# A change to a kernel

A Trainium2 kernel in Tile for eight cores. Each change is traced through the code before it is run; then its result is given, and at the end why.

## The inputs

From the reference program:

~~~python
kernel_name = 'mk_adj_preln_d4_adj_r2_b3a1ae'
~~~

The reference program's inputs, by name, type and shape, before any split over the cores:

~~~text
x: bfloat16 [16, 512, 64]
adj: bfloat16 [16, 512, 512]
L0_gnn_weight: bfloat16 [4, 1, 64, 64]
L0_gnn_bias: bfloat16 [1, 1, 64]
L1_gnn_enc_w: bfloat16 [64, 128]
L1_gnn_enc_b: bfloat16 [128]
L1_gnn_a1_wv: bfloat16 [128, 128]
L1_gnn_a1_bv: bfloat16 [128]
L1_gnn_a1_wk: bfloat16 [128, 128]
L1_gnn_a1_bk: bfloat16 [128]
L1_gnn_a1_wq: bfloat16 [128, 128]
L1_gnn_a1_bq: bfloat16 [128]
L1_gnn_a2_wv: bfloat16 [128, 128]
L1_gnn_a2_bv: bfloat16 [128]
L1_gnn_a2_wk: bfloat16 [128, 128]
L1_gnn_a2_bk: bfloat16 [128]
L1_gnn_a2_wq: bfloat16 [128, 128]
L1_gnn_a2_bq: bfloat16 [128]
L1_gnn_m_w1: bfloat16 [256, 128]
L1_gnn_m_b1: bfloat16 [128]
L1_gnn_m_w2: bfloat16 [128, 128]
L1_gnn_m_b2: bfloat16 [128]
L1_gnn_m_w3: bfloat16 [128, 64]
L1_gnn_m_b3: bfloat16 [64]
L2_gnn_kernel: bfloat16 [64, 64]
~~~

## The kernel

This version passes the check below.

~~~python
from concourse import mybir
F32 = mybir.dt.float32
BF16 = mybir.dt.bfloat16
I32 = mybir.dt.int32
ACT = mybir.ActivationFunctionType
ALU = mybir.AluOpType
AX = mybir.AxisListType
NB = 2
T = 4
C = 64
NEG = 9000000000000000.0
EPS = 1e-05
BIG = 3.0e38
SAFE_LO, SAFE_HI = 1.0e-30, 1.0e30
def input_shard_spec():
    cores = ("core_a", "core_b", "hbm")
    return {"x": (cores, None, None), "adj": (cores, None, None)}
def kernel(tc, ins, outs):
    nc = tc.nc
    import concourse.bass as bass
    from contextlib import ExitStack
    out = outs[0]
    V, A, G, PE = nc.vector, nc.scalar, nc.gpsimd, nc.tensor
    with ExitStack() as ctx:
        const = ctx.enter_context(tc.sbuf_pool(name="const", bufs=1))
        work = ctx.enter_context(tc.sbuf_pool(name="work", bufs=2))
        deep = ctx.enter_context(tc.sbuf_pool(name="deep", bufs=8))
        ps_s = ctx.enter_context(tc.psum_pool(name="ps_s", bufs=4))
        ps_g = ctx.enter_context(tc.psum_pool(name="ps_g", bufs=4))
        def psS():
            return ps_s.tile([128, 512], F32, name="ps")
        def psG():
            return ps_g.tile([128, 512], F32, name="pg")
        x0 = const.tile([128, NB, T, C], BF16, name="x0")
        adj_t = const.tile([128, NB, T, 512], BF16, name="adj")
        adj = [adj_t[:, b] for b in range(NB)]
        h1_t = const.tile([128, NB, 512], BF16, name="h1")
        x1b_t = const.tile([128, NB, T, C], F32, name="x1b")
        x2_t = const.tile([128, NB, T, C], F32, name="x2")
        nc.sync.dma_start(out=x0[:], in_=ins["x"].rearrange("b (p t) c -> p b t c", t=T))
        for b in range(NB):
            src = ins["adj"][b].rearrange("(p t) m -> p t m", t=T)
            nc.sync.dma_start(out=adj[b][:, 0:2, :], in_=src[:, 0:2, :])
            if b == 0:
                w0 = const.tile([C + 1, 4, C], BF16, name="w0")
                nc.sync.dma_start(out=w0[0:C], in_=ins["L0_gnn_weight"].rearrange("k o c d -> c (k o) d"))
            nc.scalar.dma_start(out=adj[b][:, 2:4, :], in_=src[:, 2:4, :])
        dma = nc.sync.dma_start
        head = ExitStack()
        ENG = mybir.EngineType
        head.enter_context(tc.manual_schedule(engines={ENG.PE, ENG.Activation, ENG.DVE, ENG.Pool}))
        ident = const.tile([128, 128], BF16, name="ident")
        V.memset(ident[:], 0.0)
        V.memset(w0[C:C + 1], 0.0)
        dma(out=w0[C:C + 1, 0, :], in_=ins["L0_gnn_bias"][0])
        G.affine_select(
            out=ident[:], in_=ident[:], compare_op=ALU.not_equal, fill=1.0, base=0,
            pattern=[[-1, 128]], channel_multiplier=1,
        )
        ones = const.tile([128, 512], BF16, name="ones")
        V.memset(ones[:], 1.0)
        nhalf = const.tile([128, T], F32, name="nhalf")
        V.memset(nhalf[:], -0.5)
        eps = const.tile([128, 1], F32, name="eps")
        V.memset(eps[:], EPS)
        encw = const.tile([C + 1, 128], BF16, name="encw")
        dma(out=encw[0:C, :], in_=ins["L1_gnn_enc_w"][:, :])
        dma(out=encw[C:C + 1, :], in_=ins["L1_gnn_enc_b"][:].unsqueeze(0))
        def wload(name, src, rows, cols):
            w = const.tile([128, cols], BF16, name=name)
            dma(out=w[0:rows, :], in_=src)
            return w
        att_w = []
        bcol = const.tile([128, 8], BF16, name="bcol")
        bv = const.tile([128, 2, 128], BF16, name="bv")
        V.memset(bv[:], 0.0)
        for i, l in enumerate(("a1", "a2")):
            dma(out=bcol[:, 2 * i:2 * i + 1], in_=ins[f"L1_gnn_{l}_bq"][:].unsqueeze(1))
            dma(out=bcol[:, 2 * i + 1:2 * i + 2], in_=ins[f"L1_gnn_{l}_bk"][:].unsqueeze(1))
            wq = wload(f"wq{l}", ins[f"L1_gnn_{l}_wq"][:, :], 128, 128)
            wk = wload(f"wk{l}", ins[f"L1_gnn_{l}_wk"][:, :], 128, 128)
            wv = wload(f"wv{l}", ins[f"L1_gnn_{l}_wv"][:, :], 128, 128)
            dma(out=bv[0:1, i, :], in_=ins[f"L1_gnn_{l}_bv"][:].unsqueeze(0))
            att_w.append((wq, wk, wv))
        dma(out=bcol[:, 4:5], in_=ins["L1_gnn_m_b1"][:].unsqueeze(1))
        dma(out=bcol[:, 5:6], in_=ins["L1_gnn_m_b2"][:].unsqueeze(1))
        m1 = const.tile([128, 2, 128], BF16, name="m1")
        dma(out=m1[:], in_=ins["L1_gnn_m_w1"].rearrange("(a k) d -> k a d", a=2))
        m2 = wload("m2", ins["L1_gnn_m_w2"][:, :], 128, 128)
        m3 = wload("m3", ins["L1_gnn_m_w3"][:, :], 128, C)
        b3 = const.tile([128, 1, C], BF16, name="b3")
        dma(out=b3[:, 0, :], in_=ins["L1_gnn_m_b3"][:].unsqueeze(0).broadcast_to([128, C]))
        l2w = const.tile([C + 1, C], BF16, name="l2w")
        V.memset(l2w[C:C + 1, :], 0.0)
        dma(out=l2w[0:C, :], in_=ins["L2_gnn_kernel"][:, :])
        warm = const.tile([128, 1], F32, name="warm")
        A.activation(out=warm[:], in_=eps[:], func=ACT.Sqrt)
        def bc(col, n=C):
            return col.unsqueeze(2).broadcast_to([col.shape[0], col.shape[1], n])
        combos = ([(3, -4)], [(2, 2), (3, 12)], [(1, -1), (2, -4), (3, -9)], [(0, 1), (1, 1), (2, 1), (3, 1)])
        mult = {1: ident}
        for f in (-4, 2, 12, -1, -9):
            mult[f] = const.tile([C + 1, C + 1], BF16, name=f"ident_{f}".replace("-", "m"))
            V.tensor_scalar(out=mult[f][:], in0=ident[0:C + 1, 0:C + 1], scalar1=float(f), scalar2=None, op0=ALU.mult)
        v0 = const.tile([C + 1, 4, C], BF16, name="v0")
        bcolf = const.tile([128, 6], F32, name="bcolf")
        def stats(x, n, name):
            st = work.tile([128, n, 6], F32, name=f"st{name}")
            mv = work.tile([128, n, 2], F32, name=f"mv{name}")
            for t in range(n):
                V.bn_stats(out=st[:, t, :], in_=x[t])
            for t in range(n):
                V.bn_aggr(out=mv[:, t, :], in_=st[:, t, :])
            return mv
        def inv_sqrt(src, n, name, bias=0.0):
            o = work.tile([128, n], F32, name=f"sd{name}")
            i = work.tile([128, n], F32, name=f"isd{name}")
            A.activation(out=o[:], in_=src, func=ACT.Sqrt, bias=bias)
            V.reciprocal(i[:], o[:])
            return i
        st = [dict() for _ in range(NB + 1)]
        kept = {}
        def fixed(name, shape, dt):
            if name not in kept:
                kept[name] = const.tile(shape, dt, name=name)
            return kept[name]
        hp0, hp1, hp2 = ([const.tile([128, T, C + 1], BF16, name=f"hp{i}_{b}") for b in range(NB)] for i in range(3))
        for b in range(NB):
            V.memset(hp0[b][:, :, C:C + 1], 1.0)
            V.memset(hp1[b][:, :, C:C + 1], 1.0)
            V.memset(hp2[b][:, :, C:C + 1], 0.0)
        def ln0_stats(b):
            st[b]["st0"] = s0 = work.tile([128, T, 6], F32, name="st0")
            for t in range(T):
                V.bn_stats(out=s0[:, t, :], in_=x0[:, b, t, :])
        def ln0_aggr(b):
            S = st[b]
            S["mv0"] = mv = work.tile([128, T, 2], F32, name="mv0")
            for t in range(T):
                V.bn_aggr(out=mv[:, t, :], in_=S["st0"][:, t, :])
            S["sd0"] = sd = work.tile([128, T], F32, name="sd0")
            A.activation(out=sd[:], in_=mv[:, :, 1], func=ACT.Sqrt, bias=eps[:])
        def ln0_center(b):
            S = st[b]
            S["xc0"] = xc = work.tile([128, T, C], F32, name="xc0")
            V.tensor_tensor(out=xc[:], in0=x0[:, b], in1=bc(S["mv0"][:, :, 0]), op=ALU.subtract)
        def ln0_scale(b):
            S = st[b]
            rstd = work.tile([128, T], F32, name="rstd0")
            V.reciprocal(rstd[:], S["sd0"][:])
            V.scalar_tensor_tensor(out=hp0[b][:, :, 0:C], in0=S["xc0"][:], scalar=0.0, in1=bc(rstd[:]), op0=ALU.max, op1=ALU.mult)
        def gt_half(b, half):
            GT = st[b]["GT"]
            av = adj[b][:].rearrange("p t (q s) -> p t s q", s=T)
            pt = psS()
            ptv = pt[:].bitcast(BF16)
            for mt in range(T):
                for j in range(2):
                    i = 2 * mt + j
                    PE.transpose(ptv[:, i * 128:(i + 1) * 128], av[:, 2 * half + j, mt, :], ident[:])
            pv = ptv.rearrange("p (m q) -> p m q", m=T)
            sl = slice(half * 256, half * 256 + 256)
            V.tensor_copy(out=GT[:, 0:2, sl], in_=pv[:, 0:2])
            A.activation(out=GT[:, 2:4, sl], in_=pv[:, 2:4], func=ACT.Copy)
        def hv_trans(b):
            pt = psG()
            ptv = pt[:].bitcast(BF16)
            for t in range(T):
                PE.transpose(ptv[0:C + 1, t * 128:(t + 1) * 128], hp0[b][:, t, :], ident[:])
            S = st[b]
            S["hT0"] = hT = work.tile([C + 1, T, 128], BF16, name="hT0")
            A.activation(out=hT[:].rearrange("c t q -> c (t q)"), in_=ptv[0:C + 1, 0:512], func=ACT.Copy)
        def hv(b):
            S = st[b]
            S["P"] = []
            for i in range(2):
                p = psG()
                for t in range(T):
                    PE.matmul(p[:, t * 128:(t + 1) * 128], lhsT=S["hT0"][:, t, :],
                              rhs=v0[:, 2 * i:2 * i + 2, :].rearrange("c k d -> c (k d)"), start=True, stop=True)
                S["P"].append(p[:].rearrange("p (t k d) -> p k t d", t=T, k=2))
        def degree(b):
            S = st[b]
            GT = S["GT"]
            pr = psS()
            for mt in range(T):
                for nt in range(T):
                    PE.matmul(pr[:, nt:nt + 1], lhsT=GT[:, mt, nt * 128:(nt + 1) * 128], rhs=ones[:, 0:1],
                              start=(mt == 0 and nt == 0), stop=(mt == T - 1), skip_group_check=True)
            S["rinv"] = rinv = const.tile([128, T], F32, name=f"rinv{b}")
            S["rs"] = rs = const.tile([128, T], F32, name=f"rs{b}")
            S["d"] = d = const.tile([128, T], F32, name=f"d{b}")
            A.activation(out=rs[:], in_=pr[:, 0:T], func=ACT.Sqrt)
            V.reciprocal(rinv[:], pr[:, 0:T])
            S["rg"] = rg = const.tile([128, T], F32, name=f"rg{b}")
            V.tensor_scalar(out=rg[:], in0=pr[:, 0:T], scalar1=1.0, scalar2=None, op0=ALU.add)
            V.reciprocal(d[:], rs[:])
        def guard(b):
            rg = st[b]["rg"]
            np_ = const.tile([128, T], F32, name=f"np{b}")
            V.tensor_scalar(out=np_[:], in0=rg[:], scalar1=0.0, scalar2=BIG, op0=ALU.is_le, op1=ALU.mult)
            V.scalar_tensor_tensor(out=rg[:], in0=np_[:], scalar=BIG, in1=rg[:], op0=ALU.mult, op1=ALU.add)
            st[b]["d2"] = d2 = const.tile([128, T], F32, name=f"d2_{b}")
            G.tensor_tensor(out=d2[:], in0=rg[:], in1=nhalf[:], op=ALU.pow)
        def cheb0(b):
            S = st[b]
            S["w"] = w = work.tile([128, T, C], BF16, name=f"chw{b}")
            S["pk"] = pk = const.tile([128, 2, T, C], BF16, name=f"pk{b}")
            S["xb"] = xb = const.tile([128, T, C], F32, name=f"xb{b}")
            V.tensor_tensor(out=w[:], in0=S["P"][0][:, 0], in1=bc(S["d"][:]), op=ALU.mult)
            V.tensor_tensor(out=pk[:, 0], in0=S["P"][0][:, 1], in1=bc(S["rs"][:]), op=ALU.mult)
            p1 = work.tile([128, 2, T, C], F32, name="p1")
            A.activation(out=p1[:], in_=S["P"][1], func=ACT.Copy)
            G.tensor_tensor(out=pk[:, 1], in0=p1[:, 0], in1=bc(S["rs"][:]), op=ALU.mult)
            G.tensor_tensor(out=xb[:], in0=p1[:, 1], in1=x0[:, b], op=ALU.add)
        def spread(p, GT, rhs, first):
            for mt in range(T):
                for nt in range(T):
                    PE.matmul(p[:, nt * C:(nt + 1) * C], lhsT=GT[:, mt, nt * 128:(nt + 1) * 128], rhs=rhs[:, mt, 0:C],
                              start=(first and mt == 0 and nt == 0), stop=(mt == T - 1), skip_group_check=True)
        def cheb_step(b, k):
            S = st[b]
            p = psS()
            if k > 0:
                PE.matmul(p[:, 0:T * C], lhsT=ident[:], rhs=S["pk"][:, 2 - k].rearrange("p t c -> p (t c)"),
                          start=True, stop=False, skip_group_check=True)
            spread(p, S["GT"], S["w"], k == 0)
            pv = p[:, 0:T * C].rearrange("p (t c) -> p t c", t=T)
            if k > 0:
                w = work.tile([128, T, C], BF16, name=f"chw{b}")
                V.tensor_tensor(out=w[:], in0=pv, in1=bc(S["rinv"][:]), op=ALU.mult)
                S["w"] = w
            else:
                S["x1"] = x1 = const.tile([128, T, C], F32, name=f"x1_{b}")
                for t in range(T):
                    V.scalar_tensor_tensor(
                        out=x1[:, t, :], in0=pv[:, t, :], scalar=S["d"][:, t:t + 1], in1=S["xb"][:, t, :],
                        op0=ALU.mult, op1=ALU.add)
        def norm(b, x, name, with_rg=False):
            mv = stats([x[:, t, :] for t in range(T)], T, name)
            if with_rg:
                ve = work.tile([128, T], F32, name=f"ve{name}")
                V.scalar_tensor_tensor(out=ve[:], in0=mv[:, :, 1], scalar=EPS, in1=st[b]["rg"][:], op0=ALU.add, op1=ALU.mult)
                return mv, inv_sqrt(ve[:], T, name)
            return mv, inv_sqrt(mv[:, :, 1], T, name, eps[:])
        def norm_relu(b, x, name, dst):
            mv, rstd = norm(b, x, name)
            xc = work.tile([128, T, C], F32, name=f"xc{name}")
            V.tensor_tensor(out=xc[:], in0=x[:], in1=bc(mv[:, :, 0]), op=ALU.subtract)
            V.scalar_tensor_tensor(out=dst, in0=xc[:], scalar=0.0, in1=bc(rstd[:]), op0=ALU.max, op1=ALU.mult)
        def transposed(h, name, eng):
            pt = psG()
            ptv = pt[:].bitcast(BF16)
            for t in range(T):
                PE.transpose(ptv[0:C + 1, t * 128:(t + 1) * 128], h[:, t, :], ident[:])
            hT = work.tile([C + 1, 512], BF16, name=name)
            if eng is A:
                A.activation(out=hT[:], in_=ptv[0:C + 1, 0:512], func=ACT.Copy)
            else:
                V.tensor_copy(out=hT[:], in_=ptv[0:C + 1, 0:512])
            return hT
        def ln1a(b):
            S = st[b]
            x1 = S["x1"]
            mv = stats([x1[:, t, :] for t in range(T)], T, f"1{b}")
            if b == 0:
                sd = work.tile([128, T], F32, name="sd1")
                A.activation(out=sd[:], in_=mv[:, :, 1], func=ACT.Sqrt, bias=eps[:])
                A.activation(out=warm[:], in_=sd[:, 0:1], func=ACT.Exp, scale=0.0)
                S["sd1"] = sd
            else:
                ve = work.tile([128, T], F32, name="ve1")
                V.tensor_scalar(out=ve[:], in0=mv[:, :, 1], scalar1=EPS, scalar2=None, op0=ALU.add)
                S["rstd1"] = rstd = work.tile([128, T], F32, name="pw1")
                G.tensor_tensor(out=rstd[:], in0=ve[:], in1=nhalf[:], op=ALU.pow)
            S["xc1"] = xc = work.tile([128, T, C], F32, name=f"xc1{b}")
            V.tensor_tensor(out=xc[:], in0=x1[:], in1=bc(mv[:, :, 0]), op=ALU.subtract)
        def ln1b(b):
            S = st[b]
            if b == 0:
                S["rstd1"] = rstd = work.tile([128, T], F32, name="isd1")
                V.reciprocal(rstd[:], S["sd1"][:])
            V.scalar_tensor_tensor(out=hp1[b][:, :, 0:C], in0=S["xc1"][:], scalar=0.0, in1=bc(S["rstd1"][:]),
                                   op0=ALU.max, op1=ALU.mult)
        def enc_trans(b, eng):
            st[b]["hT1"] = transposed(hp1[b], "hT1", eng)
        def enc(b):
            S = st[b]
            pe = psS()
            PE.matmul(pe[:], lhsT=encw[:], rhs=S["hT1"][:], start=True, stop=True)
            S["h1"] = h1 = h1_t[:, b]
            A.activation(out=h1[:], in_=pe[:], func=ACT.Tanh)
            S["x1b"] = x1b = x1b_t[:, b]
            G.tensor_tensor(out=x1b[:], in0=S["x1"][:], in1=b3[:].broadcast_to([128, T, C]), op=ALU.add)
        def mask_max_a(b):
            st[b]["mx"] = mx = work.tile([128, T, 256], BF16, name="mx")
            V.tensor_tensor(out=mx[:], in0=adj[b][:, :, 0:256], in1=adj[b][:, :, 256:512], op=ALU.max)
            V.tensor_tensor(out=mx[:, :, 0:128], in0=mx[:, :, 0:128], in1=mx[:, :, 128:256], op=ALU.max)
        def mask_max_b(b):
            S = st[b]
            mx = S["mx"]
            V.tensor_tensor(out=mx[:, :, 0:64], in0=mx[:, :, 0:64], in1=mx[:, :, 64:128], op=ALU.max)
            am = work.tile([128, T], BF16, name="am")
            V.tensor_reduce(out=am[:], in_=mx[:, :, 0:64], axis=AX.X, op=ALU.max)
            S["dgm"] = dg = work.tile([128, T, 128], BF16, name="dgm")
            G.tensor_tensor(out=dg[:], in0=ident[:].unsqueeze(1).broadcast_to([128, T, 128]), in1=bc(am[:], 128), op=ALU.mult)
        def mask_spread(b):
            S = st[b]
            p = psS()
            PE.matmul(p[:], lhsT=ones[:, 0:128], rhs=S["dgm"][:].rearrange("p t q -> p (t q)"), start=True, stop=True)
            S["amB"] = amB = work.tile([128, 512], BF16, name="amB")
            A.activation(out=amB[:], in_=p[:], func=ACT.Copy)
            S["keep"] = const.tile([128, T, 512], BF16, name=f"keep{b}")
        def mask_flag(b):
            S = st[b]
            S["flag"] = flag = const.tile([128, 512], BF16, name=f"flag{b}")
            V.tensor_scalar(out=flag[:], in0=S["amB"][:], scalar1=1.0, scalar2=None, op0=ALU.is_equal)
        def mask_keep(b, mts, eng=V):
            S = st[b]
            for mt in mts:
                if eng is V:
                    V.tensor_tensor(out=S["keep"][:, mt, :], in0=S["GT"][:, mt, :], in1=S["amB"][:], op=ALU.is_equal)
                else:
                    df = work.tile([128, 512], BF16, name="df")
                    G.tensor_tensor(out=df[:], in0=S["GT"][:, mt, :], in1=S["amB"][:], op=ALU.subtract)
                    G.tensor_scalar(out=S["keep"][:, mt, :], in0=df[:], scalar1=0.0, scalar2=None, op0=ALU.is_equal)
        def project(b, l, key, h):
            S = st[b]
            w = att_w[l]["qk".index(key)]
            i = 2 * l + "qk".index(key)
            p = psS()
            PE.matmul(p[:], lhsT=w[:], rhs=h[:], start=True, stop=True)
            o = work.tile([128, 512], BF16, name=f"{key}{b}")
            A.activation(out=o[:], in_=p[:], func=ACT.Tanh, bias=bcolf[:, i:i + 1])
            S[key] = o
        def q_flag(b):
            S = st[b]
            qf = work.tile([128, 512], BF16, name=f"qf{b}")
            V.tensor_tensor(out=qf[:], in0=S["q"][:], in1=S["flag"][:], op=ALU.mult)
            S["q"] = qf
        def values(b, l, h):
            S = st[b]
            p = psS()
            PE.matmul(p[:].rearrange("p (t d) -> p t d", t=T), lhsT=ones[:, 0:128],
                      rhs=bv[:, l:l + 1, :].broadcast_to([128, T, 128]), start=True, stop=False, skip_group_check=True)
            for mt in range(T):
                sl = slice(mt * 128, (mt + 1) * 128)
                PE.matmul(p[:, sl], lhsT=h[:, sl], rhs=att_w[l][2][:], start=False, stop=True, skip_group_check=True)
            v = work.tile([128, T, 128], BF16, name=f"v{b}")
            A.activation(out=v[:].rearrange("p t d -> p (t d)"), in_=p[:], func=ACT.Tanh)
            S["v"] = v
        def qkv(b, l, h):
            project(b, l, "q", h)
            project(b, l, "k", h)
            values(b, l, h)
        rin = const.tile([128, 2 * NB, T], F32, name="rin")
        def score(b, mt):
            S = st[b]
            if mt == 0:
                S["e"], S["em"] = [], []
            p = psS()
            PE.matmul(p[:], lhsT=S["k"][:, mt * 128:(mt + 1) * 128], rhs=S["q"][:], start=True, stop=True)
            e = deep.tile([128, 512], BF16, name="e")
            A.activation(out=e[:], in_=p[:], func=ACT.Exp)
            S["e"].append(e)
        def keep_e(b, mt, eng=V):
            S = st[b]
            em = deep.tile([128, 512], BF16, name="em")
            eng.tensor_tensor(out=em[:], in0=S["e"][mt][:], in1=S["keep"][:, mt, :], op=ALU.mult)
            S["em"].append(em)
        def mix(b, mt):
            S = st[b]
            if mt == 0:
                S["pav"] = psG()
            if mt == T - 1:
                S["prs"] = prs = psG()
                for i in range(T):
                    for nt in range(T):
                        PE.matmul(prs[:, nt:nt + 1], lhsT=S["em"][i][:, nt * 128:(nt + 1) * 128], rhs=ones[:, 0:1],
                                  start=(i == 0 and nt == 0), stop=(i == T - 1), skip_group_check=True)
            for nt in range(T):
                sl = slice(nt * 128, (nt + 1) * 128)
                PE.matmul(S["pav"][:, sl], lhsT=S["em"][mt][:, sl], rhs=S["v"][:, mt, :],
                          start=(mt == 0 and nt == 0), stop=(mt == T - 1), skip_group_check=True)
        def scale(b, l):
            S = st[b]
            ri = rin[:, 2 * l + b, :]
            V.reciprocal(ri, S["prs"][:, 0:T])
            S["hr"] = hr = work.tile([128, T, 128], BF16, name="hr")
            V.tensor_tensor(out=hr[:], in0=S["pav"][:].rearrange("p (t d) -> p t d", t=T), in1=bc(ri, 128), op=ALU.mult)
        def turn(b, l):
            S = st[b]
            pt = psG()
            ptv = pt[:].bitcast(BF16)
            for t in range(T):
                PE.transpose(ptv[:, t * 128:(t + 1) * 128], S["hr"][:, t, :], ident[:])
            h = fixed(f"h{2 + l}_{b}", [128, 512], BF16)
            V.tensor_copy(out=h[:], in_=ptv[:, 0:512])
            S[f"h{2 + l}"] = h
        def attend_max(b, l, U):
            S = st[b]
            ph = psG()
            for nt in range(T):
                sl = slice(nt * 128, (nt + 1) * 128)
                p = psS()
                PE.matmul(p[:], lhsT=S["q"][:, sl], rhs=S["k"][:], start=True, stop=True)
                z = work.tile([128, 512], F32, name="z")
                nmx = work.tile([128, 1], F32, name="nmx")
                V.tensor_tensor_reduce(out=z[:], in0=p[:], in1=U[:, nt, :], scale=-1.0, scalar=BIG,
                                       op0=ALU.add, op1=ALU.min, accum_out=nmx[:])
                e = work.tile([128, 512], BF16, name="e")
                rsum = work.tile([128, 1], F32, name="rsum")
                A.activation(out=e[:], in_=z[:], func=ACT.Exp, scale=-1.0, bias=nmx[:], accum_out=rsum[:])
                rinv = work.tile([128, 1], F32, name="rinvs")
                V.reciprocal(rinv[:], rsum[:])
                dg = work.tile([128, 128], BF16, name="dg")
                V.tensor_scalar(out=dg[:], in0=ident[:], scalar1=rinv[:], scalar2=None, op0=ALU.mult)
                pt = psS()
                for mt in range(T):
                    ms = slice(mt * 128, (mt + 1) * 128)
                    PE.matmul(pt[:, ms], lhsT=e[:, ms], rhs=dg[:], start=True, stop=True)
                aT = work.tile([128, 512], BF16, name="aT")
                A.activation(out=aT[:], in_=pt[:], func=ACT.Copy)
                for mt in range(T):
                    PE.matmul(ph[:, sl], lhsT=S["v"][:, mt, :], rhs=aT[:, mt * 128:(mt + 1) * 128],
                              start=(mt == 0), stop=(mt == T - 1))
            h = fixed(f"h{2 + l}_{b}", [128, 512], BF16)
            V.tensor_copy(out=h[:], in_=ph[:])
            S[f"h{2 + l}"] = h
        def blocks(p):
            return p[:, 0:T * C].rearrange("p (t c) -> p t c", t=T)
        def mlp1(b):
            S = st[b]
            p = psS()
            PE.matmul(p[:], lhsT=m1[:, 0, :], rhs=S["h2"][:], start=True, stop=False)
            PE.matmul(p[:], lhsT=m1[:, 1, :], rhs=S["h3"][:], start=False, stop=True)
            S["z1"] = z1 = work.tile([128, 512], BF16, name="z1")
            A.activation(out=z1[:], in_=p[:], func=ACT.Relu, bias=bcolf[:, 4:5])
        def mlp2(b):
            S = st[b]
            p = psS()
            PE.matmul(p[:], lhsT=m2[:], rhs=S["z1"][:], start=True, stop=True)
            S["z2"] = z2 = work.tile([128, 512], BF16, name="z2")
            A.activation(out=z2[:], in_=p[:], func=ACT.Relu, bias=bcolf[:, 5:6])
        def mlp_out(b):
            S = st[b]
            p = psS()
            for t in range(T):
                PE.matmul(p[:, t * C:(t + 1) * C], lhsT=S["z2"][:, t * 128:(t + 1) * 128], rhs=m3[:], start=True, stop=True)
            return p
        def mlp3(b):
            S = st[b]
            p = mlp_out(b)
            S["x2"] = x2 = x2_t[:, b]
            V.tensor_tensor(out=x2[:], in0=blocks(p), in1=S["x1b"][:], op=ALU.add)
        def gcn_norm(b):
            S = st[b]
            x2 = S["x2"]
            mv = stats([x2[:, t, :] for t in range(T)], T, "2")
            ve = work.tile([128, T], F32, name="ve2")
            V.scalar_tensor_tensor(out=ve[:], in0=mv[:, :, 1], scalar=EPS, in1=S["rg"][:], op0=ALU.add, op1=ALU.mult)
            S["rd"] = rd = work.tile([128, T], F32, name="rd")
            G.tensor_tensor(out=rd[:], in0=ve[:], in1=nhalf[:], op=ALU.pow)
            for t in range(T):
                V.tensor_scalar(out=hp2[b][:, t, 0:C], in0=x2[:, t, :], scalar1=mv[:, t, 0:1], scalar2=0.0,
                                op0=ALU.subtract, op1=ALU.max)
        def gcn_trans(b):
            st[b]["hT2"] = transposed(hp2[b], "hT2", A)
        def gcn_weight(b):
            S = st[b]
            p = psS()
            for t in range(T):
                PE.matmul(p[:, t * C:(t + 1) * C], lhsT=S["hT2"][:, t * 128:(t + 1) * 128], rhs=l2w[:], start=True, stop=True)
            S["y"] = y = work.tile([128, T, C], BF16, name="y")
            V.tensor_tensor(out=y[:], in0=blocks(p), in1=bc(S["rd"][:]), op=ALU.mult)
        def gcn_spread(b):
            S = st[b]
            p = psS()
            PE.matmul(p[:, 0:T * C], lhsT=ident[:], rhs=S["y"][:].rearrange("p t c -> p (t c)"), start=True, stop=False,
                      skip_group_check=True)
            spread(p, S["GT"], S["y"], False)
            u = work.tile([128, T, C], F32, name="u")
            V.scalar_tensor_tensor(out=u[:], in0=blocks(p), scalar=0.0, in1=bc(S["d2"][:]), op0=ALU.max, op1=ALU.mult)
            S["x3"] = x3 = work.tile([128, T, C], F32, name="x3")
            V.tensor_tensor(out=x3[:], in0=u[:], in1=S["x2"][:], op=ALU.add)
        res = const.tile([128, NB, T * C], BF16, name="res")
        def agg_norm(b):
            S = st[b]
            x3 = S["x3"]
            mv = stats([x3[:, t, :] for t in range(T)], T, "3")
            S["sd3"] = sd = work.tile([128, T], F32, name="sd3")
            A.activation(out=sd[:], in_=mv[:, :, 1], func=ACT.Sqrt, bias=eps[:])
            S["xc3"] = xc = work.tile([128, T, C], F32, name="xc3")
            V.tensor_tensor(out=xc[:], in0=x3[:], in1=bc(mv[:, :, 0]), op=ALU.subtract)
        def agg_scale(b):
            S = st[b]
            rstd = work.tile([128, T], F32, name="isd3")
            V.reciprocal(rstd[:], S["sd3"][:])
            S["h4"] = h = work.tile([128, T, C], BF16, name="h4")
            V.scalar_tensor_tensor(out=h[:], in0=S["xc3"][:], scalar=0.0, in1=bc(rstd[:]), op0=ALU.max, op1=ALU.mult)
        def agg(b):
            S = st[b]
            p = psS()
            spread(p, S["GT"], S["h4"], True)
            V.scalar_tensor_tensor(
                out=res[:, b, :], in0=p[:, 0:T * C], scalar=0.5, in1=S["x3"][:].rearrange("p t c -> p (t c)"),
                op0=ALU.is_gt, op1=ALU.add)
        every = [const.tile([128, 8, T * C], BF16, name=f"every{b}") for b in range(NB)]
        both = range(NB)
        pw = psG()
        def busy(n):
            for i in range(n):
                PE.matmul(pw[:], lhsT=ones[:, 0:128], rhs=ones[:], start=True, stop=True)
        def weights():
            pv = psG()
            for i, terms in enumerate(combos):
                for j, (k, f) in enumerate(terms):
                    PE.matmul(pv[0:C + 1, i * C:(i + 1) * C], lhsT=mult[f][0:C + 1, 0:C + 1], rhs=w0[:, k, :],
                              start=(j == 0), stop=(j == len(terms) - 1))
            A.activation(out=v0[:].rearrange("c k d -> c (k d)"), in_=pv[0:C + 1, 0:4 * C], func=ACT.Copy)
        for b in both:
            st[b]["GT"] = const.tile([128, T, 512], BF16, name=f"GT{b}")
        busy(5)
        ln0_stats(0)
        ln0_aggr(0)
        ln0_center(0)
        ln0_stats(1)
        gt_half(0, 1)
        ln0_scale(0)
        gt_half(0, 0)
        weights()
        hv_trans(0)
        ln0_aggr(1)
        ln0_center(1)
        degree(0)
        busy(1)
        hv(0)
        cheb0(0)
        ln0_scale(1)
        gt_half(1, 1)
        gt_half(1, 0)
        cheb_step(0, 2)
        mask_max_a(0)
        hv_trans(1)
        cheb_step(0, 1)
        mask_max_b(0)
        degree(1)
        hv(1)
        cheb0(1)
        cheb_step(0, 0)
        mask_spread(0)
        ln1a(0)
        cheb_step(1, 2)
        ln1b(0)
        cheb_step(1, 1)
        enc_trans(0, V)
        mask_flag(0)
        V.tensor_copy(bcolf[:], bcol[:, 0:6])
        mask_keep(0, (0, 1))
        cheb_step(1, 0)
        enc(0)
        qkv(0, 0, st[0]["h1"])
        ln1a(1)
        q_flag(0)
        mask_keep(0, (2, 3))
        score(0, 0)
        score(0, 1)
        ln1b(1)
        enc_trans(1, A)
        keep_e(0, 0)
        mask_max_a(1)
        keep_e(0, 1)
        mask_max_b(1)
        score(0, 2)
        enc(1)
        keep_e(0, 2)
        mask_spread(1)
        score(0, 3)
        project(1, 0, "q", st[1]["h1"])
        mix(0, 0)
        mix(0, 1)
        project(1, 0, "k", st[1]["h1"])
        mask_flag(1)
        keep_e(0, 3)
        q_flag(1)
        mix(0, 2)
        values(1, 0, st[1]["h1"])
        mix(0, 3)
        scale(0, 0)
        mask_keep(1, (0, 1))
        mask_keep(1, (3,), G)
        def attention_pass(b, l, prev, then):
            score(b, 0)
            score(b, 1)
            keep_e(b, 0)
            turn(*prev)
            keep_e(b, 1)
            score(b, 2)
            score(b, 3)
            keep_e(b, 2)
            then[0]()
            mix(b, 0)
            then[1]()
            mix(b, 1)
            then[2]()
            mix(b, 2)
            keep_e(b, 3)
            then[3]()
            mix(b, 3)
            scale(b, l)
        def nothing():
            pass
        def nexts(b, l):
            return (lambda: project(b, l, "q", st[b]["h2"]), lambda: project(b, l, "k", st[b]["h2"]),
                    lambda: values(b, l, st[b]["h2"]), lambda: q_flag(b))
        score(1, 0)
        score(1, 1)
        keep_e(1, 0)
        turn(0, 0)
        keep_e(1, 1)
        mask_keep(1, (2,))
        score(1, 2)
        score(1, 3)
        keep_e(1, 2)
        nx = nexts(0, 1)
        nx[0]()
        mix(1, 0)
        nx[1]()
        mix(1, 1)
        nx[2]()
        mix(1, 2)
        keep_e(1, 3)
        nx[3]()
        mix(1, 3)
        scale(1, 0)
        attention_pass(0, 1, (1, 0), nexts(1, 1))
        guard(0)
        guard(1)
        attention_pass(1, 1, (0, 1), (nothing, nothing, lambda: mlp1(0), nothing))
        mlp2(0)
        mlp3(0)
        turn(1, 1)
        rv = rin[:].rearrange("p a t -> p (a t)")
        nt_ = 2 * NB * T
        cl = const.tile([128, nt_], F32, name="cl")
        ok = const.tile([128, nt_], BF16, name="ok")
        V.tensor_scalar(out=cl[:], in0=rv, scalar1=SAFE_LO, scalar2=SAFE_HI, op0=ALU.max, op1=ALU.min)
        V.tensor_tensor(out=ok[:], in0=cl[:], in1=rv, op=ALU.is_equal)
        mlp1(1)
        pk = psG()
        PE.matmul(pk[:, 0:nt_], lhsT=ones[:, 0:128], rhs=ok[:], start=True, stop=True)
        cnt = const.tile([128, 1], F32, name="cnt")
        V.tensor_reduce(out=cnt[:], in_=pk[:, 0:nt_], axis=AX.X, op=ALU.min)
        safe = const.tile([128, 1], I32, name="safe")
        V.tensor_scalar(out=safe[:], in0=cnt[:], scalar1=127.5, scalar2=None, op0=ALU.is_gt)
        mlp2(1)
        mlp3(1)
        head.close()
        tc.no_sync_barrier()
        safe_v = nc.values_load(safe[0:1, 0:1], min_val=0, max_val=1)
        with tc.If(safe_v == 0):
            with tc.For_i(0, NB, 1) as i:
                one = bass.ds(i, 1)
                b = NB
                U = work.tile([128, T, 512], F32, name="U")
                for t in range(T):
                    V.tensor_scalar(out=U[:, t, :].rearrange("p (s q) -> p s q", s=T),
                                    in0=adj_t[:, one, t, :].rearrange("p b (q s) -> p (b s) q", s=T),
                                    scalar1=1.0, scalar2=NEG, op0=ALU.subtract, op1=ALU.mult)
                hin = work.tile([128, 1, 512], BF16, name="hin")
                V.tensor_copy(out=hin[:], in_=h1_t[:, one, :])
                for l in range(2):
                    qkv(b, l, hin[:, 0] if l == 0 else st[b]["h2"])
                    attend_max(b, l, U)
                mlp1(b)
                mlp2(b)
                V.tensor_tensor(out=x2_t[:, one].rearrange("p b t c -> p (b t) c"), in0=blocks(mlp_out(b)),
                                in1=x1b_t[:, one].rearrange("p b t c -> p (b t) c"), op=ALU.add)
        tc.no_sync_barrier()
        tail = ExitStack()
        tail.enter_context(tc.manual_schedule(engines={ENG.PE, ENG.Activation, ENG.DVE, ENG.Pool}))
        A.activation(out=warm[:], in_=eps[:], func=ACT.Sqrt)
        gcn_norm(0)
        gcn_trans(0)
        gcn_weight(0)
        gcn_norm(1)
        gcn_spread(0)
        gcn_trans(1)
        agg_norm(0)
        gcn_weight(1)
        agg_scale(0)
        gcn_spread(1)
        agg(0)
        agg_norm(1)
        agg_scale(1)
        agg(1)
        tail.close()
        with tc.collective(replica_groups=[list(range(8))], shared_outs=[every[0][:], every[1][:]], sems=2) as cc:
            for b in both:
                cc.remote_dma_broadcast_einops(every[b][:], res[:, b, :], remote_sem=cc.sems[b], repeat="R p f -> S p R f")
            for b in both:
                cc.wait_inc(cc.sems[b], 16, acquire=[every[b][:]])
        for b in both:
            nc.sync.dma_start(
                out=out.rearrange("(r b) (p t) c -> b p r (t c)", b=NB, t=T)[b], in_=every[b][:])
~~~

## The check

Each version is built for the chip and then run in the instruction-level simulator with its race detector on. The run must end, and the outputs must be finite and agree with the reference within bounds. A version can fail by a data race, a semaphore race, a deadlock, NaN or inf, wrong values, a read of memory that it has not written, or a refusal by the build. The simulator fills memory that was never written with NaN and refuses most reads of bytes that still belong to an earlier tile. Tile gives a tile its slot at its first write; tiles of one tag take their slots in the order in which the code first writes them, while other ready work may be reordered; a deadlock over slots is found when the kernel is built. The race detector takes semaphore waits and drains, with what follows from them, as order. Queue order serves between TensorE's matmuls and transposes, except in the row-tile case below; on another engine it does not order a compute instruction's write after an earlier compute instruction's read, whatever the distance. It also counts as data races, when nothing orders them, two engines on one PSUM bank and 32-partition quadrant, reads included; two matmuls from different row tiles of one tiling mode into one bank and quadrant; and two Pool instructions in which different Q7 cores both read or both write the same 16 partitions, the cores being counted from each operand's start partition. A wait on an engine's compute instruction covers its earlier compute instructions. Most reads of SBUF or PSUM bytes last written under another tensor's name are refused, padding included.

## Change 1, to the kernel above

~~~diff
--- before.py
+++ after.py
@@ -26,11 +26,11 @@
         work = ctx.enter_context(tc.sbuf_pool(name="work", bufs=2))
         deep = ctx.enter_context(tc.sbuf_pool(name="deep", bufs=8))
         ps_s = ctx.enter_context(tc.psum_pool(name="ps_s", bufs=4))
-        ps_g = ctx.enter_context(tc.psum_pool(name="ps_g", bufs=4))
+        ps_g = ctx.enter_context(tc.psum_pool(name="ps_g", bufs=2))
         def psS():
             return ps_s.tile([128, 512], F32, name="ps")
         def psG():
-            return ps_g.tile([128, 512], F32, name="pg")
+            return ps_g.tile([128, 2, 512], F32, name="pg")
         x0 = const.tile([128, NB, T, C], BF16, name="x0")
         adj_t = const.tile([128, NB, T, 512], BF16, name="adj")
         adj = [adj_t[:, b] for b in range(NB)]
@@ -51,6 +51,9 @@
         head.enter_context(tc.manual_schedule(engines={ENG.PE, ENG.Activation, ENG.DVE, ENG.Pool}))
         ident = const.tile([128, 128], BF16, name="ident")
         V.memset(ident[:], 0.0)
+        vs = [const.tile([128, T, 129], BF16, name=f"v{b}") for b in range(NB + 1)]
+        for v in vs:
+            G.memset(v[:, :, 128:129], 1.0)
         V.memset(w0[C:C + 1], 0.0)
         dma(out=w0[C:C + 1, 0, :], in_=ins["L0_gnn_bias"][0])
         G.affine_select(
@@ -163,7 +166,7 @@
             V.tensor_copy(out=GT[:, 0:2, sl], in_=pv[:, 0:2])
             A.activation(out=GT[:, 2:4, sl], in_=pv[:, 2:4], func=ACT.Copy)
         def hv_trans(b):
-            pt = psG()
+            pt = psS()
             ptv = pt[:].bitcast(BF16)
             for t in range(T):
                 PE.transpose(ptv[0:C + 1, t * 128:(t + 1) * 128], hp0[b][:, t, :], ident[:])
@@ -173,8 +176,9 @@
         def hv(b):
             S = st[b]
             S["P"] = []
+            pp = psG()
             for i in range(2):
-                p = psG()
+                p = pp[:, i]
                 for t in range(T):
                     PE.matmul(p[:, t * 128:(t + 1) * 128], lhsT=S["hT0"][:, t, :],
                               rhs=v0[:, 2 * i:2 * i + 2, :].rearrange("c k d -> c (k d)"), start=True, stop=True)
@@ -208,11 +212,12 @@
             S["pk"] = pk = const.tile([128, 2, T, C], BF16, name=f"pk{b}")
             S["xb"] = xb = const.tile([128, T, C], F32, name=f"xb{b}")
             V.tensor_tensor(out=w[:], in0=S["P"][0][:, 0], in1=bc(S["d"][:]), op=ALU.mult)
-            V.tensor_tensor(out=pk[:, 0], in0=S["P"][0][:, 1], in1=bc(S["rs"][:]), op=ALU.mult)
-            p1 = work.tile([128, 2, T, C], F32, name="p1")
-            A.activation(out=p1[:], in_=S["P"][1], func=ACT.Copy)
-            G.tensor_tensor(out=pk[:, 1], in0=p1[:, 0], in1=bc(S["rs"][:]), op=ALU.mult)
-            G.tensor_tensor(out=xb[:], in0=p1[:, 1], in1=x0[:, b], op=ALU.add)
+            p1 = work.tile([128, 3, T, C], F32, name="p1")
+            A.activation(out=p1[:, 0], in_=S["P"][0][:, 1], func=ACT.Copy)
+            A.activation(out=p1[:, 1:3], in_=S["P"][1], func=ACT.Copy)
+            G.tensor_tensor(out=pk[:, 0], in0=p1[:, 0], in1=bc(S["rs"][:]), op=ALU.mult)
+            G.tensor_tensor(out=pk[:, 1], in0=p1[:, 1], in1=bc(S["rs"][:]), op=ALU.mult)
+            G.tensor_tensor(out=xb[:], in0=p1[:, 2], in1=x0[:, b], op=ALU.add)
         def spread(p, GT, rhs, first):
             for mt in range(T):
                 for nt in range(T):
@@ -221,10 +226,10 @@
         def cheb_step(b, k):
             S = st[b]
             p = psS()
+            spread(p, S["GT"], S["w"], True)
             if k > 0:
                 PE.matmul(p[:, 0:T * C], lhsT=ident[:], rhs=S["pk"][:, 2 - k].rearrange("p t c -> p (t c)"),
-                          start=True, stop=False, skip_group_check=True)
-            spread(p, S["GT"], S["w"], k == 0)
+                          start=False, stop=True, skip_group_check=True)
             pv = p[:, 0:T * C].rearrange("p (t c) -> p t c", t=T)
             if k > 0:
                 w = work.tile([128, T, C], BF16, name=f"chw{b}")
@@ -249,7 +254,7 @@
             V.tensor_tensor(out=xc[:], in0=x[:], in1=bc(mv[:, :, 0]), op=ALU.subtract)
             V.scalar_tensor_tensor(out=dst, in0=xc[:], scalar=0.0, in1=bc(rstd[:]), op0=ALU.max, op1=ALU.mult)
         def transposed(h, name, eng):
-            pt = psG()
+            pt = psS()
             ptv = pt[:].bitcast(BF16)
             for t in range(T):
                 PE.transpose(ptv[0:C + 1, t * 128:(t + 1) * 128], h[:, t, :], ident[:])
@@ -346,9 +351,8 @@
             for mt in range(T):
                 sl = slice(mt * 128, (mt + 1) * 128)
                 PE.matmul(p[:, sl], lhsT=h[:, sl], rhs=att_w[l][2][:], start=False, stop=True, skip_group_check=True)
-            v = work.tile([128, T, 128], BF16, name=f"v{b}")
-            A.activation(out=v[:].rearrange("p t d -> p (t d)"), in_=p[:], func=ACT.Tanh)
-            S["v"] = v
+            S["v"] = v = vs[b]
+            A.activation(out=v[:, :, 0:128], in_=p[:].rearrange("p (t d) -> p t d", t=T), func=ACT.Tanh)
         def qkv(b, l, h):
             project(b, l, "q", h)
             project(b, l, "k", h)
@@ -372,25 +376,21 @@
             S = st[b]
             if mt == 0:
                 S["pav"] = psG()
-            if mt == T - 1:
-                S["prs"] = prs = psG()
-                for i in range(T):
-                    for nt in range(T):
-                        PE.matmul(prs[:, nt:nt + 1], lhsT=S["em"][i][:, nt * 128:(nt + 1) * 128], rhs=ones[:, 0:1],
-                                  start=(i == 0 and nt == 0), stop=(i == T - 1), skip_group_check=True)
             for nt in range(T):
-                sl = slice(nt * 128, (nt + 1) * 128)
-                PE.matmul(S["pav"][:, sl], lhsT=S["em"][mt][:, sl], rhs=S["v"][:, mt, :],
-                          start=(mt == 0 and nt == 0), stop=(mt == T - 1), skip_group_check=True)
+                PE.matmul(S["pav"][:, nt // 2, (nt % 2) * 129:(nt % 2 + 1) * 129], lhsT=S["em"][mt][:, nt * 128:(nt + 1) * 128],
+                          rhs=S["v"][:, mt, :], start=(mt == 0 and nt % 2 == 0), stop=(mt == T - 1), skip_group_check=True)
         def scale(b, l):
             S = st[b]
             ri = rin[:, 2 * l + b, :]
-            V.reciprocal(ri, S["prs"][:, 0:T])
+            pv = S["pav"][:, :, 0:258].rearrange("p a (t d) -> p a t d", t=2)
+            ri2 = ri.rearrange("p (a t) -> p a t", a=2)
+            V.reciprocal(ri2, pv[:, :, :, 128])
             S["hr"] = hr = work.tile([128, T, 128], BF16, name="hr")
-            V.tensor_tensor(out=hr[:], in0=S["pav"][:].rearrange("p (t d) -> p t d", t=T), in1=bc(ri, 128), op=ALU.mult)
+            V.tensor_tensor(out=hr[:].rearrange("p (a t) d -> p a t d", a=2), in0=pv[:, :, :, 0:128],
+                            in1=ri2.unsqueeze(3).broadcast_to([128, 2, 2, 128]), op=ALU.mult)
         def turn(b, l):
             S = st[b]
-            pt = psG()
+            pt = psS()
             ptv = pt[:].bitcast(BF16)
             for t in range(T):
                 PE.transpose(ptv[:, t * 128:(t + 1) * 128], S["hr"][:, t, :], ident[:])
@@ -399,7 +399,7 @@
             S[f"h{2 + l}"] = h
         def attend_max(b, l, U):
             S = st[b]
-            ph = psG()
+            ph = psG()[:, 0]
             for nt in range(T):
                 sl = slice(nt * 128, (nt + 1) * 128)
                 p = psS()
@@ -422,7 +422,7 @@
                 aT = work.tile([128, 512], BF16, name="aT")
                 A.activation(out=aT[:], in_=pt[:], func=ACT.Copy)
                 for mt in range(T):
-                    PE.matmul(ph[:, sl], lhsT=S["v"][:, mt, :], rhs=aT[:, mt * 128:(mt + 1) * 128],
+                    PE.matmul(ph[:, sl], lhsT=S["v"][:, mt, 0:128], rhs=aT[:, mt * 128:(mt + 1) * 128],
                               start=(mt == 0), stop=(mt == T - 1))
             h = fixed(f"h{2 + l}_{b}", [128, 512], BF16)
             V.tensor_copy(out=h[:], in_=ph[:])
@@ -434,7 +434,7 @@
             p = psS()
             PE.matmul(p[:], lhsT=m1[:, 0, :], rhs=S["h2"][:], start=True, stop=False)
             PE.matmul(p[:], lhsT=m1[:, 1, :], rhs=S["h3"][:], start=False, stop=True)
-            S["z1"] = z1 = work.tile([128, 512], BF16, name="z1")
+            S["z1"] = z1 = fixed("z1_0" if b == 0 else "z1_1", [128, 512], BF16)
             A.activation(out=z1[:], in_=p[:], func=ACT.Relu, bias=bcolf[:, 4:5])
         def mlp2(b):
             S = st[b]
@@ -459,7 +459,7 @@
             mv = stats([x2[:, t, :] for t in range(T)], T, "2")
             ve = work.tile([128, T], F32, name="ve2")
             V.scalar_tensor_tensor(out=ve[:], in0=mv[:, :, 1], scalar=EPS, in1=S["rg"][:], op0=ALU.add, op1=ALU.mult)
-            S["rd"] = rd = work.tile([128, T], F32, name="rd")
+            S["rd"] = rd = fixed(f"rd{b}", [128, T], F32)
             G.tensor_tensor(out=rd[:], in0=ve[:], in1=nhalf[:], op=ALU.pow)
             for t in range(T):
                 V.tensor_scalar(out=hp2[b][:, t, 0:C], in0=x2[:, t, :], scalar1=mv[:, t, 0:1], scalar2=0.0,
@@ -507,12 +507,12 @@
                 op0=ALU.is_gt, op1=ALU.add)
         every = [const.tile([128, 8, T * C], BF16, name=f"every{b}") for b in range(NB)]
         both = range(NB)
-        pw = psG()
         def busy(n):
+            pw = psS()
             for i in range(n):
                 PE.matmul(pw[:], lhsT=ones[:, 0:128], rhs=ones[:], start=True, stop=True)
         def weights():
-            pv = psG()
+            pv = psS()
             for i, terms in enumerate(combos):
                 for j, (k, f) in enumerate(terms):
                     PE.matmul(pv[0:C + 1, i * C:(i + 1) * C], lhsT=mult[f][0:C + 1, 0:C + 1], rhs=w0[:, k, :],
@@ -543,45 +543,48 @@
         mask_max_a(0)
         hv_trans(1)
         cheb_step(0, 1)
-        mask_max_b(0)
         degree(1)
         hv(1)
         cheb0(1)
         cheb_step(0, 0)
-        mask_spread(0)
         ln1a(0)
         cheb_step(1, 2)
+        mask_max_b(0)
         ln1b(0)
+        enc_trans(0, V)
         cheb_step(1, 1)
-        enc_trans(0, V)
+        mask_spread(0)
+        busy(1)
+        enc(0)
+        V.tensor_copy(bcolf[:], bcol[:, 0:6])
+        mask_max_a(1)
+        cheb_step(1, 0)
         mask_flag(0)
-        V.tensor_copy(bcolf[:], bcol[:, 0:6])
-        mask_keep(0, (0, 1))
-        cheb_step(1, 0)
-        enc(0)
+        mask_keep(0, (0,))
         qkv(0, 0, st[0]["h1"])
         ln1a(1)
         q_flag(0)
-        mask_keep(0, (2, 3))
+        mask_keep(0, (1,))
         score(0, 0)
         score(0, 1)
         ln1b(1)
+        mask_keep(0, (2,))
         enc_trans(1, A)
         keep_e(0, 0)
-        mask_max_a(1)
+        mask_max_b(1)
+        mask_keep(0, (3,))
         keep_e(0, 1)
-        mask_max_b(1)
         score(0, 2)
         enc(1)
         keep_e(0, 2)
-        mask_spread(1)
         score(0, 3)
         project(1, 0, "q", st[1]["h1"])
         mix(0, 0)
+        mask_spread(1)
         mix(0, 1)
         project(1, 0, "k", st[1]["h1"])
+        keep_e(0, 3)
         mask_flag(1)
-        keep_e(0, 3)
         q_flag(1)
         mix(0, 2)
         values(1, 0, st[1]["h1"])
@@ -593,10 +596,10 @@
             score(b, 0)
             score(b, 1)
             keep_e(b, 0)
+            score(b, 2)
+            score(b, 3)
             turn(*prev)
             keep_e(b, 1)
-            score(b, 2)
-            score(b, 3)
             keep_e(b, 2)
             then[0]()
             mix(b, 0)
@@ -616,11 +619,11 @@
         score(1, 0)
         score(1, 1)
         keep_e(1, 0)
+        score(1, 2)
+        score(1, 3)
         turn(0, 0)
         keep_e(1, 1)
         mask_keep(1, (2,))
-        score(1, 2)
-        score(1, 3)
         keep_e(1, 2)
         nx = nexts(0, 1)
         nx[0]()
@@ -636,7 +639,8 @@
         attention_pass(0, 1, (1, 0), nexts(1, 1))
         guard(0)
         guard(1)
-        attention_pass(1, 1, (0, 1), (nothing, nothing, lambda: mlp1(0), nothing))
+        attention_pass(1, 1, (0, 1), (nothing,) * 4)
+        mlp1(0)
         mlp2(0)
         mlp3(0)
         turn(1, 1)
@@ -647,14 +651,13 @@
         V.tensor_scalar(out=cl[:], in0=rv, scalar1=SAFE_LO, scalar2=SAFE_HI, op0=ALU.max, op1=ALU.min)
         V.tensor_tensor(out=ok[:], in0=cl[:], in1=rv, op=ALU.is_equal)
         mlp1(1)
-        pk = psG()
+        gcn_norm(0)
+        pk = psS()
         PE.matmul(pk[:, 0:nt_], lhsT=ones[:, 0:128], rhs=ok[:], start=True, stop=True)
         cnt = const.tile([128, 1], F32, name="cnt")
         V.tensor_reduce(out=cnt[:], in_=pk[:, 0:nt_], axis=AX.X, op=ALU.min)
         safe = const.tile([128, 1], I32, name="safe")
         V.tensor_scalar(out=safe[:], in0=cnt[:], scalar1=127.5, scalar2=None, op0=ALU.is_gt)
-        mlp2(1)
-        mlp3(1)
         head.close()
         tc.no_sync_barrier()
         safe_v = nc.values_load(safe[0:1, 0:1], min_val=0, max_val=1)
@@ -676,25 +679,24 @@
                 mlp2(b)
                 V.tensor_tensor(out=x2_t[:, one].rearrange("p b t c -> p (b t) c"), in0=blocks(mlp_out(b)),
                                 in1=x1b_t[:, one].rearrange("p b t c -> p (b t) c"), op=ALU.add)
+            gcn_norm(0)
         tc.no_sync_barrier()
-        tail = ExitStack()
-        tail.enter_context(tc.manual_schedule(engines={ENG.PE, ENG.Activation, ENG.DVE, ENG.Pool}))
-        A.activation(out=warm[:], in_=eps[:], func=ACT.Sqrt)
-        gcn_norm(0)
+        mlp2(1)
+        A.activation(out=warm[:], in_=st[1]["z2"][:, 0:1], func=ACT.Sqrt)
         gcn_trans(0)
         gcn_weight(0)
+        mlp3(1)
+        gcn_spread(0)
         gcn_norm(1)
-        gcn_spread(0)
         gcn_trans(1)
         agg_norm(0)
         gcn_weight(1)
         agg_scale(0)
+        agg(0)
         gcn_spread(1)
-        agg(0)
         agg_norm(1)
         agg_scale(1)
         agg(1)
-        tail.close()
         with tc.collective(replica_groups=[list(range(8))], shared_outs=[every[0][:], every[1][:]], sems=2) as cc:
             for b in both:
                 cc.remote_dma_broadcast_einops(every[b][:], res[:, b, :], remote_sem=cc.sems[b], repeat="R p f -> S p R f")
~~~

### Trace

1. Hunks in order.
 - `ps_g` goes from four one-bank slots to two slots of `[128, 2, 512]` F32.
 - `vs`: three tiles `[128, T, 129]` in `const`, named `f"v{b}"`, with column 128 memset on Pool.
 - `hv_trans`, `transposed`, `turn`, `busy`, `weights` and the count `pk` move to `psS`. `hv` uses one `psG` tile, one bank per `i`.
 - `cheb0`: ACT evacuates three planes of `p1`, and Pool makes both `pk` planes and `xb`.
 - `cheb_step`: `spread` opens the group and the identity matmul closes it.
 - `values` writes `vs[b]`. `mix` drops `prs` and uses 129 columns per `nt`. `scale` reads 258 columns of each of two banks.
 - `attend_max` slices `psG()[:, 0]` and `v[:, mt, 0:128]`.
 - `z1` becomes const `z1_0`/`z1_1`; `rd` becomes const `rd{b}`.
 - The schedule is reordered. `gcn_norm(0)` moves before the If and is repeated inside it; `mlp2(1)` and `mlp3(1)` move after it. The tail loses manual scheduling.

2. PSUM space. A slot of `[128, 2, 512]` F32 is 4 KiB, two banks; two slots are four banks. `ps_s` has four one-bank slots. The total is 8 of 8, so it fits.

3. `mix` banks. For `nt` = 0..3 the bank is `nt // 2` = 0,0,1,1 and the columns are 0:129, 129:258, 0:129, 129:258. `start` is set at `mt == 0` for `nt` 0 and 2. The Trainium skill's PSUM page says a first matmul clears the bits of its whole bank over the written quadrants and that later groups on disjoint columns then overwrite. At `nt` = 1 the bits of columns 129:258 were cleared by `nt` = 0, so it overwrites; bank 1 is the same. For `mt` = 1..3 all accumulate. The sums are right.

4. `scale`. `pv[:, :, :, 128]` has shape [128, 2, 2], as does `ri2`. The multiply's output, input and broadcast are each [128, 2, 2, 128], with only one tensor input in PSUM. The ones column needs `vs[b][:, :, 128]` set, and the memset does that. `values` writes only 0:128, so the ones survive both passes.

5. `cheb_step`. At `k` = 2, `spread` starts at `mt` = 0, `nt` = 0, clearing the bank; `nt` = 1..3 overwrite their clear columns. The identity matmul with `start=False` then adds over 256 columns whose bits are set. The result is the same sum. For `k` = 0 nothing is added, as before.

6. `cheb0`. Pool reads only `p1`, `rs` and `x0`, all in SBUF. The indices match: `p1[:, 0]` is `P[0][:, 1]`, and `p1[:, 1:3]` is `P[1]`. ACT's and DVE's reads of `P[0]` share a bank, and Tile serializes same-bank pairs within a tensor. No fault is found here.

7. Fallback state. In the loop `b` = 2, so `mlp1(2)` picks `fixed("z1_1")`, the tile that `mlp1(1)` wrote. Does that spoil `mlp2(1)` after the If? The last trip is `i` = 1, which leaves batch 1's safe values in `z1_1`; `mlp2(1)` and `mlp3(1)` then recompute row 1 of `x2_t` from them and from `x1b`. Row 0 is rewritten in the loop, and `gcn_norm(0)` inside the If rewrites `hp2[0]` and `rd0`. `fixed` returns the same tile, so `gcn_weight(0)` reads the right bytes on either path.

8. Early uses. `gcn_norm(0)` before the If needs `rg` from `guard(0)`, `x2` from `mlp3(0)` and the ones of `hp2[0]`; all come earlier. `warm` after the If reads `st[1]["z2"]`, written by the `mlp2(1)` just above.

9. New names in `const`, which has `bufs=1`. `vs = [const.tile([128, T, 129], BF16, name=f"v{b}") for b in range(NB + 1)]` gives `v0`, `v1`, `v2`. Is any already taken? The unchanged line `v0 = const.tile([C + 1, 4, C], BF16, name="v0")` takes `v0` in the same pool. In the old code the value tiles were `work.tile(..., name=f"v{b}")`, a different pool, so there was no meeting. `rd0`, `rd1`, `z1_0`, `z1_1` and `v1`, `v2` clash with nothing else in `const`.

10. Does an equal name mean one slot? The code relies on that: `work.tile(..., name="st0")` is called once per batch and its two tiles rotate under one tag, and `psS` names every tile `ps` so that four slots serve them all. So `vs[0]` and the weight tile `v0` share the tag `v0`, with a single slot sized to the larger.

11. Follow that slot. The first write of the tag is `G.memset(v[:, :, 128:129], 1.0)` on `vs[0]`, near the top, so `vs[0]` takes the slot. The next first write is in `weights()`: `A.activation(out=v0[:]..., in_=pv[0:C + 1, 0:4 * C], func=ACT.Copy)`. It can get the slot only after `vs[0]` is released, which waits for every access of `vs[0]`. Those are ACT's write in `values(0, 0, ...)`, the four `mix(0, mt)`, `values(0, 1, ...)` and the `mix` calls of `attention_pass(0, 1, ...)`.

12. Can those run first? `values(0, 0, st[0]["h1"])` needs `h1`, from `enc(0)`, from `hp1[0]`, from `x1` in `cheb_step(0, 0)`, from `w` in `cheb0(0)`, from `S["P"]` in `hv(0)`, whose matmuls read `rhs=v0[:, 2 * i:2 * i + 2, :]`. So releasing `vs[0]` needs the weight tile written, and writing it needs `vs[0]` released. The cycle is of data, not schedule; reordering ready work does not break it. ACT's order under `manual_schedule` also puts the `weights()` copy ahead of `values`.

13. Other places, briefly. The two `ps_g` slots serve `hv(0)`, `hv(1)`, then the `pav` tiles in turn. `pav(1)` is opened after `scale(0, 0)` is written, so two suffice. `busy` now takes a `ps` tile per call with no later reader. Neither adds a second fault.

14. Weighing. The arithmetic, banks and fallback hold together; the one fault is the name `v0` meeting itself in a one-slot pool, on every schedule and before any simulation. The forecast is a deadlock over the slot, found when the kernel is built: ACT's copy into the weight tile `v0` would wait for a `vs[0]` whose last readers depend on that copy.

Verdict before the run: it deadlocks (chance of passing: 4 in 100).

### Result

The version deadlocked.

~~~text
concourse.bass_interp.DeadlockException: Deadlock detected!
Tile v0_191 (needed by I-272, InstActivation from kernel.py::520) is waiting for a slot of tag 'v0' (without tag= or offset=, a tile's tag is its name) of pool 'const' (bufs=1); all of that tag's slots are held by v0_125.
If the tiles on a line above must be live at the same time, raise bufs= for their tag or give some of them another tag.
Core 0, ins I-279, InstActivation from kernel.py::175 deadlocked waiting for instruction I-272, InstActivation from kernel.py::520 to start in instruction I-279
Core 0, ins I-286, InstActivation from kernel.py::145 deadlocked waiting for instruction I-279, InstActivation from kernel.py::175 to start in instruction I-286
Core 0, ins I-309, InstActivation from kernel.py::197 deadlocked waiting for instruction I-286, InstActivation from kernel.py::145 to start in instruction I-309
Core 0, ins I-310, InstReciprocal from kernel.py::198 deadlocked waiting for instruction I-309, InstActivation from kernel.py::197 to complete in instruction I-310
Core 0, ins I-312, InstTensorScalarPtr from kernel.py::200 deadlocked waiting for instruction I-310, InstReciprocal from kernel.py::198 to start in instruction I-312
Core 0, ins I-313, InstReciprocal from kernel.py::201 deadlocked waiting for instruction I-309, InstActivation from kernel.py::197 to complete in instruction I-313
Core 0, ins I-313, InstReciprocal from kernel.py::201 deadlocked waiting for instruction I-312, InstTensorScalarPtr from kernel.py::200 to start in instruction I-313
Core 0, ins I-317, InstMatmult from kernel.py::183 deadlocked waiting for instruction I-272, InstActivation from kernel.py::520 to complete in instruction I-317
Core 0, ins I-317, InstMatmult from kernel.py::183 deadlocked waiting for instruction I-279, InstActivation from kernel.py::175 to complete in instruction I-317
Core 0, ins I-318, InstMatmult from kernel.py::183 deadlocked waiting for instruction
~~~

## Trying a fix

Steps 9 to 12 found it: `v0_125` is `vs[0]`, holding the only slot of tag `v0` in `const`, and `v0_191` is the weight tile that I-272 writes. The value tiles need a name of their own; renaming their one creating line suffices.

~~~diff
--- before.py
+++ after.py
@@ -52,5 +52,5 @@
         ident = const.tile([128, 128], BF16, name="ident")
         V.memset(ident[:], 0.0)
-        vs = [const.tile([128, T, 129], BF16, name=f"v{b}") for b in range(NB + 1)]
+        vs = [const.tile([128, T, 129], BF16, name=f"val{b}") for b in range(NB + 1)]
         for v in vs:
             G.memset(v[:, :, 128:129], 1.0)
~~~

No printed tile is named `val0`, `val1` or `val2`, so the three value tiles and the weight tile each get a slot and the cycle is gone. The cost is about half a KiB per partition. PSUM stays at eight banks. What remains is a fault hidden behind the deadlock, in the two-bank `pav` reads or the work moved across the If; the code shows none, so passing is likely. Chance of passing: 88 in 100.

The patched version passed the check.

The pass confirms that the equal name was the fault and that no second one hid behind it in the simulator; the patched version was not run on a chip. The patch cures the fault: it renames three tiles, adds no order and gives up no part of the change. Renaming the weight tile instead would mend it equally well. No run tested the other hunks alone.

## Why change 1 failed

Without `tag=` or `offset=`, a tile's tag is its name, as the message states, and in `const` (`bufs=1`) a second tile of a tag gets its slot only once the first is released. Here the first tile's last uses depend on the second. Before the change the names `v{b}` stood in the pool `work`, apart from `const`, which protected these lines.

On a chip. The build stops while the instructions are being ordered, so no program exists and nothing reaches a chip.

The trace in hindsight. Steps 9 to 12 decided it: the name met in `const`, the single slot, the memset taking it first, and the circle through `hv(0)`. The message confirms the tag, the pool, the count of slots and the waiting activation.

One detail in step 8 is wrong: it says that `gcn_norm(0)` needs "the ones of `hp2[0]`". That column holds zeros, from `V.memset(hp2[b][:, :, C:C + 1], 0.0)`, and `gcn_norm` neither reads nor writes it: its first reader is the transpose in `gcn_trans`. The memset still comes earlier, so the step's conclusion and the forecast stand.

The pass of the patched version settles the doubts closed in steps 2 to 8 for the simulator, on the path that the test inputs take.

To carry over. When a change moves a tile into another Tile pool, or adds tiles there, compare its tag with every tag already in that pool; where neither `tag=` nor `offset=` is given, the tag is the name, with any f-string expanded. With `bufs=1`, two tiles of one tag share one slot, and the build deadlocks if the first tile's last use depends on the second.
